# A change to a kernel

A Trainium2 kernel in Tile for eight cores. Each change is traced through the code before it is run; then its result is given, and at the end why.

## The inputs

From the reference program:

~~~python
kernel_name = 'mk_conv_attn_hybrid_d2_conv_nhwc256_r2_bd814d'
~~~

The reference program's inputs, by name, type and shape, before any split over the cores:

~~~text
x: bfloat16 [4, 32, 32, 128]
L0_conv_Wq: bfloat16 [128, 128]
L0_conv_Wk: bfloat16 [128, 128]
L0_conv_Wv: bfloat16 [128, 128]
L0_conv_w_lr: bfloat16 [128]
L0_conv_w_forget: bfloat16 [128]
L0_conv_w_eta: bfloat16 [128]
L0_conv_w1_0: bfloat16 [128, 256]
L0_conv_w2_0: bfloat16 [256, 128]
L0_conv_w1_1: bfloat16 [128, 256]
L0_conv_w2_1: bfloat16 [256, 128]
L1_attn_Wt: bfloat16 [128, 32]
L1_attn_Wx: bfloat16 [128, 32]
L1_attn_bh: bfloat16 [32]
L1_attn_Wa: bfloat16 [32, 1]
L1_attn_ba: bfloat16 [1]
L1_ffn_Wr: bfloat16 [128, 8]
L1_ffn_br: bfloat16 [8]
L1_ffn_ln_g: bfloat16 [8, 128]
L1_ffn_ln_b: bfloat16 [8, 128]
L1_ffn_W1: bfloat16 [8, 128, 512]
L1_ffn_b1: bfloat16 [8, 512]
L1_ffn_W2: bfloat16 [8, 512, 128]
L1_ffn_b2: bfloat16 [8, 128]
~~~

## The kernel

This version passes the check below. Parts that the changes do not touch are left out, as marked.

~~~python
import math
import ml_dtypes
import numpy as np
import concourse.bass as bass
from concourse import mybir
AF = mybir.ActivationFunctionType
ALU = mybir.AluOpType
AX = mybir.AxisListType
BF = mybir.dt.bfloat16
F32 = mybir.dt.float32
PSUM = bass.MemoryType.PSUM
GC1 = math.sqrt(2.0 / math.pi)
GA = 0.044715
NT = 32
# ... lines 15 to 17 left out
def _consts():
# ... lines 19 to 30 left out
    band = ((p[:, None] <= s[None, :]) & (s[None, :] <= p[:, None] + 31)).astype(np.float32)
# ... lines 32 to 41 left out
def kernel(tc, ins, outs):
    nc = tc.nc
    pe, ve, ac, gp, sp = nc.tensor, nc.vector, nc.scalar, nc.gpsimd, nc.sync
    half = nc.partition_id() % 2
    half_ve = half
# ... lines 47 to 53 stand in the diff
        n = in_.shape[0]
        if e not in ph_:
            ph_[e] = cst.tile([128, 8], F32, name="pw%d" % len(ph_))
            gp.memset(ph_[e][:], e)
        if pre is not None:
            ve.tensor_scalar(out, in_, pre[0], None, pre[1])
            in_ = out
        gp.tensor_tensor(out, in_, ph_[e][0:n, 0 : in_.shape[1]], ALU.pow)
    def mm(out, lhsT, rhs, start, stop, skip=False):
        return pe.matmul(out, lhsT, rhs, start=start, stop=stop, skip_group_check=skip)
    with tc.tile_pool(name="cst", bufs=1) as cst:
        eyef = cst.tile([128, 128], F32, name="eyef")
        eyeb = cst.tile([128, 128], BF, name="eyeb")
        band = cst.tile([128, 160], BF, name="band")
# ... lines 68 to 74 stand in the diff
        wq = cst.tile([128, 128], BF, name="wq")
        wv = cst.tile([128, 128], BF, name="wv")
        w10 = cst.tile([128, 256], BF, name="w10")
        a_w = cst.tile([128, 2, 128], BF, name="a_w")
# ... lines 79 to 81 left out
        dum = cst.tile([1, 4], F32, name="dum")
        ve.memset(dum[:], 0.0)
        ac.activation(dum[0:1, 0:1], dum[0:1, 1:2], AF.Gelu_apprx_tanh)
        sp.dma_start(out=xall[:, 0:4, :], in_=xv[:, 0:4, :])
        ac.dma_start(out=xall[:, 4:8, :], in_=xv[:, 4:8, :])
        gp.dma_start(out=eyeb[:], in_=cb_d[:, 0:128])
        sp.dma_start(out=g4[:], in_=cf_d[:, 0:128])
        ac.dma_start(out=wkx[:, 0:128], in_=ins["L0_conv_Wk"][:, :])
        for i, n in enumerate(("L0_conv_w_lr", "L0_conv_w_forget", "L0_conv_w_eta")):
            (sp, ac, gp)[i].dma_start(out=wkx[:, 128 + i : 129 + i], in_=ins[n].rearrange("(a b) -> a b", b=1))
        sp.dma_start(out=lg[:].rearrange("p a b -> p (a b)"), in_=cf_d[:, 128:640])
        ac.dma_start(out=wv[:], in_=ins["L0_conv_Wv"][:, :])
        sp.dma_start(out=ind[:].rearrange("p a b -> p (a b)"), in_=cf_d[:, 640:896])
        sp.dma_start(out=w10[:], in_=ins["L0_conv_w1_0"][:, :])
        sp.dma_start(out=a_w[:], in_=ins["L0_conv_w2_0"].rearrange("(c p) d -> p c d", p=128))
# ... lines 97 to 103 stand in the diff
        bh4 = cst.tile([128, 1], BF, name="bh4")
        wabd = cst.tile([128, 4], BF, name="wabd")
        w1 = cst.tile([128, 8, 512], BF, name="w1")
        w2 = cst.tile([128, 8, 4, 128], BF, name="w2")
        wr_b = cst.tile([128, 8], BF, name="wr_b")
        br_b = cst.tile([1, 8], BF, name="br_b")
        lngb = cst.tile([8, 2, 128], BF, name="lngb")
        b1r = cst.tile([32, 128], BF, name="b1r")
        b2r = cst.tile([8, 128], BF, name="b2r")
        onesr = cst.tile([1, 128], BF, name="onesr")
        gp.memset(wabd[:], 0.0)
        gp.memset(onesr[:], 1.0)
        loads = []
        ld = lambda o, i: loads.append((o, i))
        ld(xwin[:, 1:4, :], xf[bass.ds(half * 512 + 112, 384), :].rearrange("(g p) c -> p g c", p=128))
        ld(xwin[0:16, 0, :], xf[bass.ds(half * 496, 16), :])
        ld(xwin[16:128, 0, :], xf[bass.ds(half * 512, 112), :])
        ld(xwin[0:16, 4, :], xf[bass.ds(half * 512 + 496, 16), :])
        ld(xwin[16:32, 4, :], xf[bass.ds(half * 496 + 512, 16), :])
        ld(wq[:], ins["L0_conv_Wq"][:, :])
        ld(lngb[:, 0, :], ins["L1_ffn_ln_g"][:, :])
        ld(lngb[:, 1, :], ins["L1_ffn_ln_b"][:, :])
        ld(b1r[:], ins["L1_ffn_b1"].rearrange("e (c p) -> (e c) p", p=128))
# ... lines 127 to 134 stand in the diff
            ld(wabd[32 * g : 32 * g + 32, g : g + 1], ins["L1_attn_Wa"][:, :])
        ld(wr_b[:], ins["L1_ffn_Wr"][:, :])
        ld(br_b[:], ins["L1_ffn_br"].rearrange("(a b) -> a b", a=1))
        ld(b2r[:], ins["L1_ffn_b2"][:, :])
        for o, i in loads[0:6]:
            sp.dma_start(out=o, in_=i)
        del loads[0:6]
        for e in range(8):
            ld(w1[:, e, :], ins["L1_ffn_W1"][e, :, :])
            ld(w2[:, e, :, :], ins["L1_ffn_W2"][e, :, :].rearrange("(c p) d -> p c d", p=128))
# ... lines 145 to 149 left out
        gnsb = cst.tile([128, 2], F32, name="gnsb")
        coef = lambda n, w=32: cst.tile([128, w], F32, name=n)
        sT, omf, eta, bt, b2, rb, rb2, soe, ooe = (coef(n) for n in ("sT", "omf", "eta", "bt", "b2", "rb", "rb2", "soe", "ooe"))
        al, bpre = coef("al", 33), coef("bpre", 33)
        kbT = cst.tile([128, 1024], BF, name="kbT")
# ... lines 155 to 161 stand in the diff
        bT = cst.tile([128, 8], BF, name="bT")
        ks31 = cst.tile([64, 128], BF, name="ks31")
        qtok = cst.tile([128, 5, 128], BF, name="qtok")
        v32 = lambda t: t[:].rearrange("p (t i) -> p t i", i=32)
        bc = lambda c, a, n: c[:, a : a + n, None].to_broadcast([128, n, 32])
        with tc.tile_pool(name="su", bufs=1) as su, tc.tile_pool(name="sups", bufs=1, space=PSUM) as sups:
            st = su.tile([128, 2, 6], F32, name="st")
            pxt = []
            for h in range(2):
                p = sups.tile([128, 512], BF, name="pxt%d" % h)
                for j in range(4):
                    pe.transpose(p[:, 128 * j : 128 * j + 128], xall[:, 4 * h + j, :], eyeb[:])
                ve.bn_stats(st[:, h, :], p[:])
                pxt.append(p)
            mv = su.tile([128, 2], F32, name="mv")
# ... lines 177 to 281 left out
            wn = [128, 128, 128, 128, 32]
# ... lines 283 to 305 left out
        ET = mybir.EngineType
        with (
            tc.tile_pool(name="sc", bufs=1) as sc,
            tc.tile_pool(name="scps", bufs=1, space=PSUM) as scps,
            tc.manual_schedule(engines={ET.PE, ET.Activation, ET.DVE, ET.Pool}),
        ):
            gc = sc.tile([128, 8, 1024], BF, name="gc")
            hist = sc.tile([128, 8, 256], BF, name="hist")
            def tk(shape):
                return scps.tile(shape, F32, name="tk", tag="tk", bufs=3)
            def glp_piece(b):
# ... lines 317 to 322 left out
                def fin():
                    for c in range(2):
                        rw = slice(32 * c, 32 * c + 32)
# ... lines 326 to 350 left out
            A, B, D = a_w[:], b_w[:], d_w[:]
# ... lines 352 to 363 left out
            def pa_prefetch(pa, t):
# ... lines 365 to 369 left out
                for j in range(nh):
                    rows = 32 * ((t - 2) % 4 + 1) if j == nh - 1 else 128
# ... lines 372 to 375 left out
            def st_(shape, name, dt=BF, bufs=2):
                return sc.tile(shape, dt, name=name, tag=name, bufs=bufs)
# ... lines 378 to 388 left out
            U = {"A": flat(A), "B": B, "D": flat(D)}
            us = sc.tile([128, 256], F32, name="us", tag="us", bufs=2)
            ve.tensor_scalar(us[:], U["D"], ooe[:, 0:1], None, ALU.mult)
            vD = None
            for t in range(NT):
                tok = slice(32 * t, 32 * t + 32)
                last = t == NT - 1
                rs_ = (t + 1) % 8 == 0
# ... lines 397 to 402 left out
                p1 = scps.tile([128, 32], F32, name="ph", tag="ph", bufs=1)
# ... lines 404 to 406 left out
                h1 = st_([128, 32], "h1")
# ... lines 408 to 416 left out
                if last:
# ... lines 418 to 421 left out
                    fpre = sc.tile([128, 256], F32, name="fpre")
# ... lines 423 to 434 left out
                g1 = st_([128, 64], "g1")
# ... lines 436 to 441 left out
                p2 = scps.tile([128, 32], F32, name="ph", tag="ph", bufs=1)
# ... lines 443 to 475 left out
                p3 = scps.tile([128, 32], F32, name="ph", tag="ph", bufs=1)
# ... lines 477 to 503 left out
                td = tk([32, 128])
                mm(td[:], dh1[:], eyeb[:], True, True)
                dh1t = st_([32, 128], "dh1t")
                ac.activation(dh1t[:], td[:], AF.Copy)
                da0 = st_([64, 128], "da0", BF, 4)
                ve.tensor_tensor(da0[:], pd0[:], d0t[:], ALU.mult)
                for o, i in loads[2 * t : 2 * t + 2] if t < NT - 1 else loads[2 * t :]:
                    sp.dma_start(out=o, in_=i)
                for c in range(0 if last else 2):
                    sp.dma_start(
                        out=hist[32 * (t % 4) : 32 * (t % 4) + 32, t // 4, 128 * c : 128 * c + 128],
# ... lines 515 to 526 stand in the diff
                    mm(pgd[:, 128 * c : 128 * c + 128], gdh[:, 128 * c : 128 * c + 128], gdh[:, 256:384], True, True)
                for f in pre[len(pre) - late :] if late else []:
                    f()
# ... lines 530 to 552 stand in the diff
                tail = {}
                if not last:
                    if vD is None:
                        nvD = vds
                    else:
                        nvD = st_([128, 256], "vD", F32)
                        gp.tensor_tensor(nvD[:], vD[:], vds[:], ALU.add)
                    if rs_:
                        sc_ = st_([128, 256], "vD", F32)
                        gp.tensor_scalar(sc_[:], nvD[:], bpre[:, t + 1 : t + 2], 0.0, ALU.mult, ALU.add)
                        nvD = sc_
                    vD = nvD
                    us = st_([128, 256], "us", F32)
                    gp.tensor_scalar(us[:], new["D"][:], ooe[:, t + 1 : t + 2], 0.0, ALU.mult, ALU.add)
                    gp.tensor_tensor(us[:], us[:], vD[:], ALU.add)
                    for f in pool_extra[0:1]:
                        f()
                    del pool_extra[0:1]
                    if t == 10:
# ... lines 572 to 577 stand in the diff
                            mm(p[:, 256 * i + 128 * c : 256 * i + 128 * c + 128], new[n][:, 128 * c : 128 * c + 128], eyeb[:], True, True)
                    DT = st_([128, 256], "DT")
                    def Dtr(hold=hold, tr=tr):
                        hold["D"] = tk([128, 256])
                        tr(hold["D"], "D", 0)
                    def DTc(DT=DT, hold=hold, t=t, rs_=rs_):
                        if rs_:
                            ac.activation(DT[:], hold["D"][:], AF.Copy)
                        else:
                            ac.activation(DT[:], hold["D"][:], AF.Copy, scale=b2[:, t + 1 : t + 2])
# ... lines 588 to 590 left out
                    def Btr(tr=tr, hold=hold):
                        tr(hold["p"], "B", 1)
                    ABn = st_([128, 2, 256], "ABT")
                    def ABTc(ABn=ABn, hold=hold):
                        ac.activation(ABn[:].rearrange("p a b -> p (a b)"), hold["p"][:], AF.Copy)
# ... lines 596 to 599 left out
                        npiece += 1
                    pa = npa
                U = new
# ... lines 603 to 668 stand in the diff
                    mm(p[:], W[:, 128 * c : 128 * c + 128], src[:, a:b], True, True)
                    ac.activation(g[:, c, a:b], p[:], AF.Gelu_apprx_tanh)
            return g
# ... lines 672 to 745 stand in the diff
        def hadd(eng, r0, n):
            dst = sub_ap(H, r0 * (R + 1), [[R + 1, n], [32, 5], [1, 32]])
# ... lines 748 to 899 stand in the diff
~~~

## The check

Each version is built for the chip and then run in the instruction-level simulator with its race detector on. The run must end, and the outputs must be finite and agree with the reference within bounds. A version can fail by a data race, a semaphore race, a deadlock, NaN or inf, wrong values, a read of memory that it has not written, or a refusal by the build. The simulator fills memory that was never written with NaN and refuses most reads of bytes that still belong to an earlier tile. Tile gives a tile its slot at its first write; tiles of one tag take their slots in the order in which the code first writes them, while other ready work may be reordered; a deadlock over slots is found when the kernel is built.

## Change 1, to the kernel above

~~~diff
--- before.py
+++ after.py
@@ -47,7 +47,11 @@
     cf_np, cb_np, mk_np = _consts()
     cf_d = nc.inline_tensor(cf_np, "constf")
     cb_d = nc.inline_tensor(cb_np, "constb")
-    mk_d = nc.inline_tensor(mk_np, "constm")
+    mk_d = nc.inline_tensor(mk_np.astype(ml_dtypes.bfloat16), "constm")
+    hm_np = np.zeros((64, 2), np.float32)
+    hm_np[0:32, 0] = 1.0
+    hm_np[32:64, 1] = 1.0
+    hm_d = nc.inline_tensor(hm_np, "consth")
     xf = ins["x"].rearrange("b h w c -> (b h w) c")
     ph_ = {}
     def powr(out, in_, pre, e):
@@ -68,7 +72,7 @@
         g4 = cst.tile([128, 128], F32, name="g4")
         lg = cst.tile([128, 4, 128], F32, name="lg")
         ind = cst.tile([128, 8, 32], F32, name="ind")
-        maskt = cst.tile([128, 32, 4], F32, name="maskt")
+        maskt = cst.tile([128, 32, 4], BF, name="maskt")
         xall = cst.tile([128, 8, 128], BF, name="xall")
         xv = xf.rearrange("(j p) c -> p j c", p=128)
         wkx = cst.tile([128, 131], BF, name="wkx")
@@ -97,7 +101,8 @@
         sp.dma_start(out=b_w[:], in_=ins["L0_conv_w1_1"][:, :])
         sp.dma_start(out=d_w[:], in_=ins["L0_conv_w2_1"].rearrange("(c p) d -> p c d", p=128))
         gp.memset(glp[:], 0.0)
-        xown = cst.tile([128, 4, 128], BF, name="xown")
+        xown = cst.tile([128, 2, 2, 128], BF, name="xown")
+        xnat = cst.tile([128, 4, 128], BF, name="xnat")
         xwin = cst.tile([128, 5, 128], BF, name="xwin")
         wt4 = cst.tile([128, 32], BF, name="wt4")
         wx4 = cst.tile([128, 32], BF, name="wx4")
@@ -127,8 +132,12 @@
         ld(eyef[:], cf_d[:, 896:1024])
         ld(band[:], cb_d[:, 128:288])
         ld(maskt[:].rearrange("p a b -> p (a b)"), mk_d[bass.ds(half, 1), :, :].rearrange("a p f -> (a p) f"))
-        ld(xown[:], xf[bass.ds(half * 512, 512), :].rearrange("(p g) c -> p g c", g=4))
+        ld(xnat[:], xf[bass.ds(half * 512, 512), :].rearrange("(g p) c -> p g c", p=128))
+        for h in range(2):
+            ld(xown[:, h, :, :], xf[bass.ds(half * 512 + 256 * h, 256), :].rearrange("(p g) c -> p g c", g=2))
         ld(wt4[:], ins["L1_attn_Wt"][:, :])
+        hm = cst.tile([64, 1], F32, name="hm")
+        ld(hm[:], hm_d[:, bass.ds(half, 1)])
         ld(wx4[:], ins["L1_attn_Wx"][:, :])
         for g in range(4):
             ld(bh4[32 * g : 32 * g + 32, :], ins["L1_attn_bh"].rearrange("(a b) -> a b", b=1))
@@ -155,7 +164,7 @@
         kvbT = cst.tile([128, 1024], BF, name="kvbT")
         cc_ = cst.tile([128, 8, 32], F32, name="cc")
         c2 = cst.tile([128, 8, 32], F32, name="c2")
-        fw = cst.tile([128, 4, 256], BF, name="fw")
+        mine = [cst.tile([128, 2, 128], BF, name="mine%d" % i) for i in range(2)]
         fws = cst.tile([128, 4, 256], BF, name="fws")
         w1g = cst.tile([128, 8, 512], BF, name="w1g")
         gT = cst.tile([128, 8], F32, name="gT")
@@ -515,12 +524,16 @@
                         in_=da0[32 * c : 32 * c + 32, :],
                     )
                 new = {n: st_([128, 256], "w" + n) for n in "ABD"}
+                hc = bass.ds(half * 128, 128)
                 def upd(v, name):
                     w = new[name]
+                    if last:
+                        i = "0ABD".index(name)
+                        ve.scalar_tensor_tensor(w[:, 0:128], U[name][:, hc], ooe[:, t : t + 1], v[:, hc], ALU.mult, ALU.add)
+                        ve.tensor_scalar(mine[i // 2][:, i % 2, :], w[:, 0:128], bpre[:, 32:33], None, ALU.mult)
+                        return
                     ve.scalar_tensor_tensor(w[:], U[name], ooe[:, t : t + 1], v, ALU.mult, ALU.add)
-                    if last:
-                        ve.tensor_scalar(fw[:, 1 + "AB".index(name), :], w[:], bpre[:, 32:33], None, ALU.mult)
-                    elif rs_:
+                    if rs_:
                         ve.tensor_scalar(w[:], w[:], bpre[:, t + 1 : t + 2], None, ALU.mult)
                 pgd = tk([128, 256])
                 for c in range(2):
@@ -530,23 +543,24 @@
                 for c in range(2):
                     mm(vA[:, 128 * c : 128 * c + 128], g0t[:, 128 * c : 128 * c + 128], dh1t[:], t == 0 and c == 0, False, True)
                 upd(vA, "A")
-                vds = st_([128, 256], "vds", F32)
-                ac.activation(vds[:], pgd[:], AF.Copy)
-                gp.tensor_tensor(new["D"][:], us[:], vds[:], ALU.add)
-                if last:
-                    gp.tensor_scalar(fw[:, 3, :], new["D"][:], bpre[:, 32:33], 0.0, ALU.mult, ALU.add)
-                elif rs_:
+                if not last:
+                    vds = st_([128, 256], "vds", F32)
+                    ac.activation(vds[:], pgd[:], AF.Copy)
+                    gp.tensor_tensor(new["D"][:], us[:], vds[:], ALU.add)
+                if rs_ and not last:
                     gp.tensor_scalar(new["D"][:], new["D"][:], bpre[:, t + 1 : t + 2], 0.0, ALU.mult, ALU.add)
                 if last:
-                    for c in range(2):
-                        pfl = tk([128, 128])
-                        mm(pfl[:], ks31[32 * c : 32 * c + 32, :], da0[32 * c : 32 * c + 32, :], True, True)
-                        cs = slice(128 * c, 128 * c + 128)
-                        ve.tensor_tensor(fw[:, 0, cs], fpre[:, cs], pfl[:], ALU.add)
+                    pfl = tk([128, 128])
+                    mm(pfl[:], ks31[:], da0[:], True, True)
+                    ve.tensor_tensor(mine[0][:, 0, :], fpre[:, hc], pfl[:], ALU.add)
                 if not last:
                     mm(npa[:], da0[:], glp[:, t + 1].rearrange("p a b -> p (a b)"), False, True, True)
                 mm(vB, gdh[:, 384:512], hd[:], t == 0, False, True)
                 upd(vB, "B")
+                if last:
+                    wD = new["D"]
+                    ve.tensor_tensor(wD[:, 0:128], us[:, hc], pgd[:, hc], ALU.add)
+                    ve.tensor_scalar(mine[1][:, 1, :], wD[:, 0:128], bpre[:, 32:33], None, ALU.mult)
                 if rs_ and not last:
                     for v in (vA, vB):
                         ac.activation(v, v, AF.Copy, scale=bpre[:, t + 1 : t + 2])
@@ -572,6 +586,8 @@
                         gp.tensor_tensor(ks[:], ktok[:], cc_[:, :, 31:32].to_broadcast([128, 8, 128]), ALU.mult)
                         for c in range(2):
                             sp.dma_start(out=ks31[32 * c : 32 * c + 32, :], in_=ks[96:128, 7, :])
+                    if t == 14:
+                        gp.tensor_scalar(ks31[:], ks31[:], hm[:, 0:1], 0.0, ALU.mult, ALU.add)
                     hold = {}
                     def tr(p, n, i, new=new):
                         for c in range(2):
@@ -603,66 +619,94 @@
         rest(tc, nc, locals())
 def rest(tc, nc, L):
     pe, ve, ac, gp, sp = nc.tensor, nc.vector, nc.scalar, nc.gpsimd, nc.sync
+    ET = mybir.EngineType
     powr = L["powr"]
     mm, ins, outs, cst = L["mm"], L["ins"], L["outs"], L["cst"]
-    eyeb, eyef, fw, fws, gnsb = L["eyeb"], L["eyef"], L["fw"], L["fws"], L["gnsb"]
-    xown, xwin, wq = L["xown"], L["xwin"], L["wq"]
+    eyeb, eyef, mine, fws = L["eyeb"], L["eyef"], L["mine"], L["fws"]
+    xown, xnat, xwin = L["xown"], L["xnat"], L["xwin"]
+    w1, w1g, w2, gT, bT, dum = L["w1"], L["w1g"], L["w2"], L["gT"], L["bT"], L["dum"]
     NW = 544
-    with tc.tile_pool(name="r", bufs=1) as r, tc.tile_pool(name="rps", bufs=1, space=PSUM) as rps:
+    wn = [128, 128, 128, 128, 32]
+    f3 = lambda t: t.rearrange("p a b -> p (a b)")
+    with (
+        tc.tile_pool(name="r", bufs=1) as r,
+        tc.tile_pool(name="rps", bufs=1, space=PSUM) as rps,
+        tc.manual_schedule(engines={ET.PE}),
+    ):
         big = lambda shape=(128, 512), dt=F32: rps.tile(list(shape), dt, name="big", tag="big", bufs=4)
-        acc_ = lambda shape=(128, 512), dt=F32: rps.tile(list(shape), dt, name="acc_", tag="acc_", bufs=4)
-        f3 = lambda t: t.rearrange("p a b -> p (a b)")
-        mine = r.tile([128, 512], BF, name="mine")
-        every = r.tile([128, 8, 512], BF, name="every")
-        ve.tensor_copy(mine[:], f3(fw[:])[:, bass.ds(L["half_ve"] * 512, 512)])
-        wn = [128, 128, 128, 128, 32]
-        qtok = L["qtok"]
-        lngb, b1r, w1, w1g, gT, bT = L["lngb"], L["b1r"], L["w1"], L["w1g"], L["gT"], L["bT"]
+        acc_ = lambda shape=(128, 512), dt=F32: rps.tile(list(shape), dt, name="acc_", tag="acc_", bufs=3)
+        one = lambda shape=(128, 512), dt=F32: rps.tile(list(shape), dt, name="one", tag="one", bufs=1)
+        sb = lambda shape, name, dt=F32: r.tile(shape, dt, name=name)
+        every = [sb([128, 8, 2, 128], "every%d" % i, BF) for i in range(2)]
+        with tc.collective(replica_groups=[list(range(8))], shared_outs=[every[0][:], every[1][:]], sems=2) as col:
+            for i in range(2):
+                col.remote_dma_broadcast_einops(
+                    every[i][:].rearrange("p r a b -> p r (a b)"),
+                    f3(mine[i][:]),
+                    remote_sem=col.sems[i],
+                    repeat="R p f -> S p R f",
+                )
+            for i in range(2):
+                col.wait_inc(col.sems[i], 16, acquire=[every[i][:]])
         pgb = big([128, 2, 8], BF)
         for i in range(2):
-            pe.transpose(pgb[:, i, :], lngb[:, i, :], eyeb[0:8, 0:8])
+            pe.transpose(pgb[:, i, :], L["lngb"][:, i, :], eyeb[0:8, 0:8])
         ve.tensor_copy(gT[:], pgb[:, 0, :])
         ve.tensor_copy(bT[:], pgb[:, 1, :])
-        pb1 = big([128, 32], BF)
-        pe.transpose(pb1[:], b1r[:], eyeb[0:32, 0:32])
-        b1s = r.tile([128, 32], F32, name="b1s")
-        ve.tensor_copy(b1s[:], pb1[:])
         pqT = big([128, 1024], BF)
         for w in range(5):
             n = wn[w]
-            pe.transpose(pqT[:, 128 * w : 128 * w + n], qtok[0:n, w, :], eyeb[0:n, 0:n])
-        qT = r.tile([128, NW], BF, name="qT")
+            pe.transpose(pqT[:, 128 * w : 128 * w + n], L["qtok"][0:n, w, :], eyeb[0:n, 0:n])
+        qT = sb([128, NW], "qT", BF)
         ac.activation(qT[:], pqT[:, 0:NW], AF.Copy)
+        pb1 = big([128, 32], BF)
+        pe.transpose(pb1[:], L["b1r"][:], eyeb[0:32, 0:32])
+        b1s = sb([128, 32], "b1s")
+        ve.tensor_copy(b1s[:], pb1[:])
+        pbr = big([128, 8])
+        mm(pbr[:], L["onesr"][:], L["br_b"][:], True, True)
+        brs = sb([128, 8], "brs")
+        ve.tensor_copy(brs[:], pbr[:])
+        qeye = sb([128, 128], "qeye", BF)
+        ve.tensor_scalar(qeye[:], eyeb[:], 0.25, None, ALU.mult)
+        pXa = one([128, 2, 128])
+        pXb = acc_([128, 3, 128])
+        pN = [acc_([128, 2, 128]) for _ in range(2)]
+        pX = [pXa[:, 0, :], pXa[:, 1, :], pXb[:, 0, :], pXb[:, 1, :], pXb[0:32, 2, :]]
+        for w in range(5):
+            n = wn[w]
+            mm(pX[w], eyeb[0:n, 0:n], xwin[0:n, w, :], w in (0, 2), False, True)
+        for g in range(4):
+            mm(pN[g // 2][:, g % 2, :], eyeb[:], xnat[:, g, :], g % 2 == 0, False, True)
+        pbb = big([128, 32])
+        for e in range(8):
+            for c in range(4):
+                mm(pbb[:, 4 * e + c : 4 * e + c + 1], w1[:, e, 128 * c : 128 * c + 128], bT[:, e : e + 1], True, True)
+        b1f = sb([128, 32], "b1f")
+        ve.tensor_tensor(b1f[:], pbb[:], b1s[:], ALU.add)
         for e in range(8):
             ve.tensor_scalar(w1g[:, e, :], w1[:, e, :], gT[:, e : e + 1], None, ALU.mult)
-        wrf = r.tile([128, 8], F32, name="wrf")
+        wrf = sb([128, 8], "wrf")
         gp.tensor_copy(wrf[:], L["wr_b"][:])
-        pbr = big([128, 8])
-        mm(pbr[:], L["onesr"][:], L["br_b"][:], True, True)
-        brs = r.tile([128, 8], F32, name="brs")
-        ve.tensor_copy(brs[:], pbr[:])
-        qp = r.tile([128, 192], BF, name="qp")
+        qp = sb([128, 192], "qp", BF)
         gp.memset(qp[:], 0.0)
-        mv = r.tile([128, 5, 2], F32, name="mv2")
-        ve.memset(mv[:], 1.0)
-        qeye = r.tile([128, 128], BF, name="qeye")
-        ve.tensor_scalar(qeye[:], eyeb[:], 0.25, None, ALU.mult)
-        with tc.collective(replica_groups=[list(range(8))], shared_outs=[every[:]], sems=1) as col:
-            (recv,) = col.sems
-            col.remote_dma_broadcast_einops(every[:], mine[:], remote_sem=recv, repeat="R p f -> S p R f")
-            col.wait_inc(recv, 16, acquire=[every[:]])
+        mv = sb([128, 5, 2], "mv2")
+        gp.memset(mv[:], 1.0)
+        warm = big()
+        for i in range(8):
+            mm(warm[:], eyeb[:], w1[:, i % 8, :], True, True)
         def mean(i, eng):
-            pm = big([128, 256])
+            pm = big([128, 2, 128])
             for b in range(4):
-                mm(pm[:], qeye[:], every[:, 2 * b + i // 2, 256 * (i % 2) : 256 * (i % 2) + 256], b == 0, b == 3)
+                mm(pm[:], qeye[:], every[i // 2][:, 2 * b : 2 * b + 2, i % 2, :], b == 0, b == 3)
             if eng is ac:
-                ac.activation(fws[:, i, :], pm[:], AF.Copy)
+                ac.activation(fws[:, i, :], f3(pm[:]), AF.Copy)
             else:
-                ve.tensor_copy(fws[:, i, :], pm[:])
+                ve.tensor_copy(fws[:, i, :], f3(pm[:]))
             return fws[:, i, :]
         splits = [(0, 272), (272, 544)]
         def mlp_up(W, src, name):
-            g = r.tile([128, 2, NW], BF, name=name)
+            g = sb([128, 2, NW], name, BF)
             for a, b in splits:
                 for c in range(2):
                     p = big([128, 272])
@@ -672,74 +716,74 @@
         W10 = mean(0, ac)
         A = mean(1, ve)
         g0 = mlp_up(W10, qT, "mg0")
-        B = mean(2, ve)
-        h1 = r.tile([128, NW], BF, name="mh1")
+        h1 = sb([128, NW], "mh1", BF)
+        ph = []
         for a, b in splits:
             p = big([128, 272])
             mm(p[:], eyeb[:], qT[:, a:b], True, False)
+            ph.append(p)
+        B = mean(2, ve)
+        for (a, b), p in zip(splits, ph):
             for c in range(2):
                 mm(p[:], A[:, 128 * c : 128 * c + 128], g0[:, c, a:b], False, c == 1)
             ve.tensor_copy(h1[:, a:b], p[:])
         D = mean(3, ve)
         g1 = mlp_up(B, h1, "mg1")
-        dum = L["dum"]
         ac.activation(dum[0:1, 0:1], g1[0:1, 1, NW - 1 : NW], AF.Exp)
-        pX = acc_([128, 4, 128])
-        pX4 = acc_([32, 128])
-        pO = [acc_([128, 2, 128]) for _ in range(2)]
-        def tok_sum(dst, a, n, lhs_x, x_in, first, close):
-            mm(dst, lhs_x, x_in, first, False, True)
-            mm(dst, h1[:, a], eyeb[:], False, False, True)
+        wcol = [slice(128 * w, 128 * w + wn[w]) for w in range(5)]
+        ncol = [slice(16 + 128 * g, 144 + 128 * g) for g in range(4)]
+        for w in range(5):
+            mm(pX[w], h1[:, wcol[w]], eyeb[:], False, False, True)
+        for g in range(4):
+            mm(pN[g // 2][:, g % 2, :], h1[:, ncol[g]], eyeb[:], False, False, True)
+        dcol = lambda c: D[:, 128 * c : 128 * c + 128]
+        for w in range(5):
             for c in range(2):
-                mm(dst, g1[:, c, a], D[:, 128 * c : 128 * c + 128], False, close and c == 1, True)
-        for w in range(5):
-            n = wn[w]
-            dst = pX[:, w, :] if w < 4 else pX4[:]
-            tok_sum(dst, slice(128 * w, 128 * w + n), n, eyeb[0:n, 0:n], xwin[0:n, w, :], w in (0, 4), True)
+                mm(pX[w], g1[:, c, wcol[w]], dcol(c), False, c == 1, True)
         for g in range(4):
-            tok_sum(pO[g // 2][:, g % 2, :], slice(16 + g, 528, 4), 128, eyeb[:], xown[:, g, :], g % 2 == 0, False)
-        xlw = r.tile([128, 5, 128], BF, name="xlw")
-        st = r.tile([128, 5, 6], F32, name="st2")
-        rsd = r.tile([128, 5], F32, name="rsd")
-        nmr = r.tile([128, 5], F32, name="nmr")
-        pxl = big([128, 1024], BF)
-        for w in range(5):
-            n = wn[w]
-            src = pX[:, w, :] if w < 4 else pX4[:]
-            ve.bn_stats(st[0:n, w, :], src)
-        for w in range(5):
-            ve.bn_aggr(mv[0 : wn[w], w, :], st[0 : wn[w], w, :])
-        powr(rsd[:], f3(mv[:, :, 1:2]), (1e-5, ALU.add), -0.5)
-        ve.scalar_tensor_tensor(nmr[:], f3(mv[:, :, 0:1]), -1.0, rsd[:], ALU.mult, ALU.mult)
-        for w in range(5):
-            n = wn[w]
-            src = pX[:, w, :] if w < 4 else pX4[:]
-            if w in (1, 3):
-                ac.activation(xlw[0:n, w, :], src, AF.Identity, bias=nmr[0:n, w : w + 1], scale=rsd[0:n, w : w + 1])
+            for c in range(2):
+                mm(pN[g // 2][:, g % 2, :], g1[:, c, ncol[g]], dcol(c), False, False, True)
+        xlw = sb([128, 5, 128], "xlw", BF)
+        st = sb([128, 5, 6], "st2")
+        rsd = sb([128, 5], "rsd")
+        nmr = sb([128, 5], "nmr")
+        xlT = sb([128, NW], "xlT", BF)
+        for ws in ((0, 1), (2, 3, 4)):
+            for w in ws:
+                ve.bn_stats(st[0 : wn[w], w, :], pX[w])
+            for w in ws:
+                ve.bn_aggr(mv[0 : wn[w], w, :], st[0 : wn[w], w, :])
+            s = slice(ws[0], ws[-1] + 1)
+            powr(rsd[:, s], f3(mv[:, s, 1:2]), (1e-5, ALU.add), -0.5)
+        for ws in ((0, 1), (2, 3, 4)):
+            s = slice(ws[0], ws[-1] + 1)
+            ve.scalar_tensor_tensor(nmr[:, s], f3(mv[:, s, 0:1]), -1.0, rsd[:, s], ALU.mult, ALU.mult)
+            pxl = big([128, 1024], BF)
+            for w in ws:
+                n = wn[w]
+                if w in (1, 3):
+                    ac.activation(xlw[0:n, w, :], pX[w], AF.Identity, bias=nmr[0:n, w : w + 1], scale=rsd[0:n, w : w + 1])
+                else:
+                    ve.tensor_scalar(xlw[0:n, w, :], pX[w], mv[0:n, w, 0:1], rsd[0:n, w : w + 1], ALU.subtract, ALU.mult)
+                pe.transpose(pxl[:, 128 * w : 128 * w + n], xlw[0:n, w, :], eyeb[0:n, 0:n])
+            if ws[0] == 0:
+                ac.activation(xlT[:, 0:256], pxl[:, 0:256], AF.Copy)
             else:
-                ve.tensor_scalar(xlw[0:n, w, :], src, mv[0:n, w, 0:1], rsd[0:n, w : w + 1], ALU.subtract, ALU.mult)
-            pe.transpose(pxl[:, 128 * w : 128 * w + n], xlw[0:n, w, :], eyeb[0:n, 0:n])
-        xlT = r.tile([128, NW], BF, name="xlT")
-        ac.activation(xlT[:, 0:272], pxl[:, 0:272], AF.Copy)
-        ve.tensor_copy(xlT[:, 272:NW], pxl[:, 272:NW])
-        pbb = big([128, 32])
-        for e in range(8):
-            for c in range(4):
-                mm(pbb[:, 4 * e + c : 4 * e + c + 1], w1[:, e, 128 * c : 128 * c + 128], bT[:, e : e + 1], True, True)
-        b1f = r.tile([128, 32], F32, name="b1f")
-        ve.tensor_tensor(b1f[:], pbb[:], b1s[:], ALU.add)
+                ve.tensor_copy(xlT[:, 256:NW], pxl[:, 256:NW])
         pqa = big([128, 128])
         pka = big([128, 160])
         for g in range(4):
             mm(pqa[32 * g : 32 * g + 32, :], L["wt4"][:], xlT[:, 16 + 128 * g : 144 + 128 * g], True, True)
+        for g in range(4):
             mm(pka[32 * g : 32 * g + 32, :], L["wx4"][:], xlT[:, 128 * g : 128 * g + 160], True, True)
-        kk = r.tile([128, 160], BF, name="kk")
+        kk = sb([128, 160], "kk", BF)
         ve.tensor_scalar(qp[:, 31:159], pqa[:], L["bh4"][:, 0:1], None, ALU.add)
         ac.activation(kk[:], pka[:], AF.Copy)
         R = 192
-        H = r.tile([128, 32, R], BF, name="H")
-        T = r.tile([128, 32, 128], BF, name="T")
+        H = sb([128, 32, R], "H", BF)
+        T = sb([128, 32, 128], "T", BF)
         pe_ = big([128, 32, 4])
+        mm(f3(pe_[:]), eyeb[:], f3(L["maskt"][:]), True, False, True)
         def sub_ap(t, off, dims):
             a = t[:]
             return bass.AP(a.tensor, a.offset + off, [list(a.ap[0])] + dims)
@@ -748,152 +792,201 @@
             i0 = sub_ap(qp, r0, [[1, n], [32, 5], [1, 32]])
             i1 = sub_ap(kk, r0, [[1, n], [32, 5], [0, 32]])
             eng.tensor_tensor(dst, i0, i1, ALU.add)
-        with tc.manual_schedule(engines={mybir.EngineType.PE}):
-            for r0, n, eng in ((0, 2, ve), (2, 2, ve), (4, 4, ve), (8, 4, gp), (12, 4, ve), (16, 4, ve), (20, 4, gp), (24, 4, ve), (28, 4, ve)):
+        with tc.manual_schedule(engines={ET.Activation}):
+            for r0, n, eng in ((0, 2, ve), (2, 2, ve), (4, 4, gp), (8, 4, ve), (12, 4, ve), (16, 4, gp), (20, 4, ve), (24, 4, gp), (28, 4, ve)):
                 hadd(eng, r0, n)
                 ac.activation(T[:, r0 : r0 + n, :], H[:, r0 : r0 + n, 31:159], AF.Tanh)
                 for q in range(r0, r0 + n):
-                    mm(pe_[:, q, :], T[:, q, :], L["wabd"][:], True, True)
-            warm = big()
-            for _ in range(10):
-                mm(warm[:, 0:256], eyeb[:], T[:, 30:32, :].rearrange("p a b -> p (a b)"), True, True)
-            em = r.tile([128, 32, 4], F32, name="em")
-            ve.tensor_tensor(f3(em[:]), f3(pe_[:]), f3(L["maskt"][:]), ALU.add)
-            mx = r.tile([128, 4], F32, name="mx")
-            ve.reduce_max(mx[:], em[:].rearrange("p r g -> p g r"), AX.X)
-            ve.tensor_tensor(em[:], em[:], mx[:, None, :].to_broadcast([128, 32, 4]), ALU.subtract)
-            exs = r.tile([128, 32, 4], F32, name="exs")
-            ac.activation(f3(exs[:]), f3(em[:]), AF.Exp)
-            ac.activation(dum[0:1, 1:2], exs[0:1, 0, 0:1], AF.Gelu)
-            sm = r.tile([128, 4], F32, name="sm")
-            ve.reduce_sum(sm[:], exs[:].rearrange("p r g -> p g r"), AX.X)
-            rsm = r.tile([128, 4], F32, name="rsm")
-            ve.reciprocal(rsm[:], sm[:])
-            aw = r.tile([128, 4, 32], BF, name="aw")
-            ve.tensor_tensor(aw[:], exs[:].rearrange("p r g -> p g r"), rsm[:, :, None].to_broadcast([128, 4, 32]), ALU.mult)
-            st3 = r.tile([128, 4, 6], F32, name="st3")
-            mv3 = r.tile([128, 4, 2], F32, name="mv3")
-            bandv = L["band"][:].rearrange("p (a b) -> p a b", b=32)
-            for h in range(2):
-                ad = r.tile([128, 2, 5, 32], BF, name="ad", tag="ad", bufs=2)
-                ve.tensor_tensor(
-                    ad[:],
-                    aw[:, 2 * h : 2 * h + 2, None, :].to_broadcast([128, 2, 5, 32]),
-                    bandv[:, None, :, :].to_broadcast([128, 2, 5, 32]),
-                    ALU.mult,
-                )
-                adf = ad[:].rearrange("p g a b -> p g (a b)")
-                pat = big([128, 2, 128], BF)
-                pat2 = big([32, 2, 128], BF)
-                for g in range(2):
-                    pe.transpose(pat[:, g, :], adf[:, g, 0:128], eyeb[:])
-                    pe.transpose(pat2[:, g, :], adf[:, g, 128:160], eyeb[:])
-                at = r.tile([128, 2, 128], BF, name="at", tag="at", bufs=2)
-                at2 = r.tile([32, 2, 128], BF, name="at2", tag="at2", bufs=2)
-                ac.activation(at[:], pat[:], AF.Copy)
-                ve.tensor_copy(at2[:], pat2[:])
-                for G in range(4):
-                    for g in range(2):
-                        w = 2 * h + g
-                        dst = pO[G // 2][32 * w : 32 * w + 32, G % 2, :]
-                        mm(dst, at[:, g, G::4], xlw[:, w, :], False, False, True)
-                        mm(dst, at2[:, g, G::4], xlw[0:32, w + 1, :], False, True, True)
-            warm = big()
-            for _ in range(12):
-                mm(warm[:, 0:256], eyeb[:], at[:].rearrange("p a b -> p (a b)"), True, True)
-            for G in range(4):
-                ve.bn_stats(st3[:, G, :], pO[G // 2][:, G % 2, :])
-            for G in range(4):
+                    mm(pe_[:, q, :], T[:, q, :], L["wabd"][:], False, q == 31, True)
+        pP = one([128, 4, 128])
+        pcol = [slice(16 + 256 * (i // 2) + i % 2, 16 + 256 * (i // 2) + 256, 2) for i in range(4)]
+        for i in range(4):
+            mm(pP[:, i, :], eyeb[:], xown[:, i // 2, i % 2, :], i == 0, False, True)
+            mm(pP[:, i, :], h1[:, pcol[i]], eyeb[:], False, False, True)
+            for c in range(2):
+                mm(pP[:, i, :], g1[:, c, pcol[i]], dcol(c), False, False, True)
+        mx = sb([128, 4], "mx")
+        ve.reduce_max(mx[:], pe_[:].rearrange("p r g -> p g r"), AX.X)
+        em = sb([128, 32, 4], "em")
+        ve.tensor_tensor(em[:], pe_[:], mx[:, None, :].to_broadcast([128, 32, 4]), ALU.subtract)
+        exs = sb([128, 32, 4], "exs")
+        ac.activation(f3(exs[:]), f3(em[:]), AF.Exp)
+        ac.activation(dum[0:1, 1:2], exs[0:1, 0, 0:1], AF.Gelu)
+        sm = sb([128, 4], "sm")
+        ve.reduce_sum(sm[:], exs[:].rearrange("p r g -> p g r"), AX.X)
+        rsm = sb([128, 4], "rsm")
+        ve.reciprocal(rsm[:], sm[:])
+        bandv = L["band"][:].rearrange("p (a b) -> p a b", b=32)
+        ats = []
+        for g in range(4):
+            ad = sb([128, 5, 32], "ad%d" % g, BF)
+            ve.scalar_tensor_tensor(
+                ad[:], exs[:, None, :, g].to_broadcast([128, 5, 32]), rsm[:, g : g + 1], bandv, ALU.mult, ALU.mult
+            )
+            pat = big([128, 128], BF)
+            pat2 = big([32, 128], BF)
+            pe.transpose(pat[:], f3(ad[:])[:, 0:128], eyeb[:])
+            pe.transpose(pat2[:], f3(ad[:])[:, 128:160], eyeb[:])
+            at = sb([128, 128], "at%d" % g, BF)
+            at2 = sb([32, 128], "at2%d" % g, BF)
+            ac.activation(at[:], pat[:], AF.Copy)
+            ve.tensor_copy(at2[:], pat2[:])
+            ats.append((at, at2))
+            if g:
+                attend(mm, pN, ats, xlw, g - 1)
+        attend(mm, pN, ats, xlw, 3)
+        st3 = sb([128, 4, 6], "st3")
+        mv3 = sb([128, 4, 2], "mv3")
+        r12 = sb([128, 4], "r12")
+        r1 = sb([128, 4], "r1")
+        t12 = sb([128, 4], "t12")
+        ir2 = sb([128, 4], "ir2")
+        nm3 = sb([128, 4], "nm3")
+        for h in range(2):
+            s = slice(2 * h, 2 * h + 2)
+            for G in (2 * h, 2 * h + 1):
+                ve.bn_stats(st3[:, G, :], pN[h][:, G % 2, :])
+            for G in (2 * h, 2 * h + 1):
                 ve.bn_aggr(mv3[:, G, :], st3[:, G, :])
-            var = f3(mv3[:, :, 1:2])
-            r12 = r.tile([128, 4], F32, name="r12")
-            r1 = r.tile([128, 4], F32, name="r1")
-            t12 = r.tile([128, 4], F32, name="t12")
-            ir2 = r.tile([128, 4], F32, name="ir2")
-            ve.tensor_scalar(t12[:], var, 1.0 + 1e-5, 1e-10, ALU.mult, ALU.add)
-            powr(r12[:], t12[:], None, -0.5)
-            powr(r1[:], var, (1e-5, ALU.add), -0.5)
-            ve.tensor_tensor(ir2[:], t12[:], r12[:], ALU.mult)
-            xn = r.tile([128, 4, 128], F32, name="xn")
-            x3 = r.tile([128, 4, 128], F32, name="x3")
-            xnTb = r.tile([128, 512], BF, name="xnTb")
-            xnTf = r.tile([128, 512], F32, name="xnTf")
-            for h in range(2):
-                pxn = big([128, 256])
-                for g in range(2):
-                    G = 2 * h + g
-                    ve.tensor_scalar(xn[:, G, :], pO[h][:, g, :], mv3[:, G, 0:1], r12[:, G : G + 1], ALU.subtract, ALU.mult)
-                    pe.transpose(pxn[:, 128 * g : 128 * g + 128], xn[:, G, :], eyef[:])
-                ac.activation(xnTb[:, 256 * h : 256 * h + 256], pxn[:], AF.Copy)
-                ve.tensor_copy(xnTf[:, 256 * h : 256 * h + 256], pxn[:])
-            for h in range(2):
-                ve.tensor_copy(x3[:, 2 * h : 2 * h + 2, :], pO[h][:])
-            ve.tensor_tensor(ir2[:], ir2[:], r1[:], ALU.mult)
-            w2 = L["w2"]
-            acc = x3
-            omine = [r.tile([128, 2, 128], BF, name="omine%d" % i) for i in range(2)]
-            we = r.tile([128, 4, 8], F32, name="we")
-            def up(e, c):
-                p = big([128, 512])
-                mm(p[:], w1g[:, e, 128 * c : 128 * c + 128], xnTb[:], True, True)
-                h = r.tile([128, 512], BF, name="h", tag="h", bufs=8)
-                ac.activation(h[:], p[:], AF.Gelu, bias=b1f[:, 4 * e + c : 4 * e + c + 1])
-                return h
-            with tc.manual_schedule(engines={mybir.EngineType.Activation}):
-                hs = [up(0, c) for c in range(4)]
-                plg = acc_([128, 4, 8])
-                for g in range(4):
-                    mm(plg[:, g, :], xnTf[:, 128 * g : 128 * g + 128], wrf[:], True, True)
-                lo = r.tile([128, 4, 8], F32, name="lo")
-                ve.tensor_tensor(lo[:], plg[:], ir2[:, :, None].to_broadcast([128, 4, 8]), ALU.mult)
-                ve.tensor_tensor(lo[:], lo[:], brs[:, None, :].to_broadcast([128, 4, 8]), ALU.add)
-                m8 = r.tile([128, 4, 8], F32, name="m8")
-                for g in range(4):
-                    ve.max(m8[:, g, :], lo[:, g, :])
-                mid = r.tile([128, 4], F32, name="mid")
-                ve.tensor_tensor(mid[:], f3(m8[:, :, 0:1]), f3(m8[:, :, 1:2]), ALU.add)
-                u = r.tile([128, 4, 8], F32, name="u")
-                ve.scalar_tensor_tensor(u[:], mid[:, :, None].to_broadcast([128, 4, 8]), -0.5, lo[:], ALU.mult, ALU.add)
-                sel = r.tile([128, 4, 8], F32, name="sel")
-                ve.tensor_tensor(sel[:], lo[:], m8[:, :, 1:2].to_broadcast([128, 4, 8]), ALU.is_ge)
-                weT = r.tile([8, 512], BF, name="weT")
+            ve.tensor_scalar(t12[:, s], f3(mv3[:, s, 1:2]), 1.0 + 1e-5, 1e-10, ALU.mult, ALU.add)
+            powr(r12[:, s], t12[:, s], None, -0.5)
+        for w in range(4):
+            for g in range(2):
+                dst = pP[64 * (w % 2) : 64 * (w % 2) + 64, 2 * (w // 2) + g, :]
+                mm(dst, ats[w][0][:, g::2], xlw[:, w, :], False, False, True)
+                mm(dst, ats[w][1][:, g::2], xlw[0:32, w + 1, :], False, False, True)
+        xn = sb([128, 4, 128], "xn")
+        xnTb = sb([128, 512], "xnTb", BF)
+        xnTf = sb([128, 512], "xnTf")
+        for h in range(2):
+            s = slice(2 * h, 2 * h + 2)
+            pxn = big([128, 256])
+            ve.scalar_tensor_tensor(nm3[:, s], f3(mv3[:, s, 0:1]), -1.0, r12[:, s], ALU.mult, ALU.mult)
+            for g in range(2):
+                G = 2 * h + g
+                if g == 1:
+                    ac.activation(xn[:, G, :], pN[h][:, g, :], AF.Identity, bias=nm3[:, G : G + 1], scale=r12[:, G : G + 1])
+                else:
+                    ve.tensor_scalar(xn[:, G, :], pN[h][:, g, :], mv3[:, G, 0:1], r12[:, G : G + 1], ALU.subtract, ALU.mult)
+                pe.transpose(pxn[:, 128 * g : 128 * g + 128], xn[:, G, :], eyef[:])
+            ac.activation(xnTb[:, 256 * h : 256 * h + 256], pxn[:], AF.Copy)
+            ve.tensor_copy(xnTf[:, 256 * h : 256 * h + 256], pxn[:])
+        powr(r1[:], f3(mv3[:, :, 1:2]), (1e-5, ALU.add), -0.5)
+        ve.tensor_tensor(ir2[:], t12[:], r12[:], ALU.mult)
+        ve.tensor_tensor(ir2[:], ir2[:], r1[:], ALU.mult)
+        omine = [sb([128, 2, 128], "omine%d" % i, BF) for i in range(2)]
+        allo = [sb([128, 8, 256], "allo%d" % i, BF) for i in range(2)]
+        of = outs[0].rearrange("b h w c -> (b h w c)").rearrange("(r h p f) -> h p r f", r=8, h=2, p=128)
+        weP = sb([128, 4, 8], "weP")
+        parts = [(0, 384), (384, 512)]
+        rows = [[slice(0, 128), slice(0, 128), slice(0, 64), slice(0, 64)], [None, None, slice(64, 128), slice(64, 128)]]
+        def up(k, e, c):
+            a, b = parts[k]
+            p = big([128, 512])
+            mm(p[:, 0 : b - a], w1g[:, e, 128 * c : 128 * c + 128], xnTb[:, a:b], True, True)
+            h = r.tile([128, b - a], BF, name="h", tag="h%d" % k, bufs=8)
+            ac.activation(h[:], p[:, 0 : b - a], AF.Gelu, bias=b1f[:, 4 * e + c : 4 * e + c + 1])
+            return h
+        def down(k, e, c, h, po):
+            first = c == 0
+            for i in range(4):
+                rw = rows[k][i]
+                if rw is None:
+                    continue
+                cols = slice(256 * (i // 2) + i % 2, 256 * (i // 2) + 256, 2) if k == 0 and i < 2 else slice(i % 2 + (256 if k == 0 else 0), None, 2)
+                mm(po[rw, i, :], h[:, cols], w2[:, e, c, :], first and i == (0, 2)[k], c == 3, True)
+        with tc.manual_schedule(engines={ET.Activation}):
+            hs = [up(0, 0, c) for c in range(4)]
+            plg = acc_([128, 4, 8])
+            for g in range(4):
+                mm(plg[:, g, :], xnTf[:, 128 * g : 128 * g + 128], wrf[:], True, True)
+            lo = sb([128, 4, 8], "lo")
+            ve.tensor_tensor(lo[:], plg[:], ir2[:, :, None].to_broadcast([128, 4, 8]), ALU.mult)
+            ve.tensor_tensor(lo[:], lo[:], brs[:, None, :].to_broadcast([128, 4, 8]), ALU.add)
+            m8 = sb([128, 4, 8], "m8")
+            for g in range(4):
+                ve.max(m8[:, g, :], lo[:, g, :])
+            mid = sb([128, 4], "mid")
+            ve.tensor_tensor(mid[:], f3(m8[:, :, 0:1]), f3(m8[:, :, 1:2]), ALU.add)
+            u = sb([128, 4, 8], "u")
+            ve.scalar_tensor_tensor(u[:], mid[:, :, None].to_broadcast([128, 4, 8]), -0.5, lo[:], ALU.mult, ALU.add)
+            sel = sb([128, 4, 8], "sel")
+            ve.tensor_tensor(sel[:], lo[:], m8[:, :, 1:2].to_broadcast([128, 4, 8]), ALU.is_ge)
+            we = sb([128, 4, 8], "we")
+            weTf = sb([8, 512], "weTf")
+            weT = sb([8, 512], "weT", BF)
+            acc = None
+            accB = None
+            def gather(k, e, po, acc):
+                nacc = r.tile([128, 4, 128], F32, name="acc", tag="acc", bufs=2)
+                for i in range(4):
+                    rw = rows[k][i]
+                    if rw is None:
+                        continue
+                    dst = omine[i // 2][rw, i % 2, :] if e == 7 else nacc[rw, i, :]
+                    if acc is None:
+                        ve.tensor_scalar(dst, po[rw, i, :], weP[rw, i, e : e + 1], None, ALU.mult)
+                    else:
+                        ve.scalar_tensor_tensor(dst, po[rw, i, :], weP[rw, i, e : e + 1], acc[rw, i, :], ALU.mult, ALU.add)
+                return nacc
+            for k in range(2):
                 for e in range(8):
                     nhs = []
                     po = acc_([128, 4, 128])
                     for c in range(4):
                         if e < 7:
-                            nhs.append(up(e + 1, c))
-                        if e == 0 and c == 1:
+                            nhs.append(up(k, e + 1, c))
+                        elif k == 0:
+                            nhs.append(up(1, 0, c))
+                        if k == 0 and e == 0 and c == 3:
                             ac.activation(f3(u[:]), f3(u[:]), AF.Tanh)
                             ve.tensor_scalar(u[:], u[:], 0.5, 0.5, ALU.mult, ALU.add)
                             ve.tensor_tensor(we[:], u[:], sel[:], ALU.mult)
-                        for g in range(4):
-                            mm(po[:, g, :], hs[c][:, 128 * g : 128 * g + 128], w2[:, e, c, :], c == 0 and g == 0, c == 3, True)
-                    if e == 1:
-                        pwt = acc_([8, 512])
-                        for g in range(4):
-                            mm(pwt[:, 128 * g : 128 * g + 128], we[:, g, :], eyef[:], True, True)
-                        ve.tensor_copy(weT[:], pwt[:])
-                    if e == 2:
-                        pb2 = acc_([128, 4, 128])
-                        for g in range(4):
-                            mm(pb2[:, g, :], weT[:, 128 * g : 128 * g + 128], L["b2r"][:], True, True)
+                        down(k, e, c, hs[c], po)
+                        if k == 0 and e == 1 and c == 1:
+                            pwt = big([8, 512])
+                            for g in range(4):
+                                mm(pwt[:, 128 * g : 128 * g + 128], we[:, g, :], eyef[:], True, True)
+                            ve.tensor_copy(weTf[:], pwt[:])
+                            ve.tensor_copy(weT[:], weTf[:])
+                        if k == 0 and e == 1 and c == 3:
+                            pwp = big([128, 4, 8])
+                            for i in range(4):
+                                cols = slice(256 * (i // 2) + i % 2, 256 * (i // 2) + 256, 2)
+                                mm(pwp[:, i, :], weTf[:, cols], eyef[0:8, 0:8], True, True)
+                            ve.tensor_copy(weP[:], pwp[:])
+                            acc = gather(0, 0, po0, None)
+                    if k == 0 and e == 2:
+                        for i in range(4):
+                            cols = slice(256 * (i // 2) + i % 2, 256 * (i // 2) + 256, 2)
+                            mm(pP[:, i, :], weT[:, cols], L["b2r"][:], False, True, True)
                         na = r.tile([128, 4, 128], F32, name="acc", tag="acc", bufs=2)
-                        ve.tensor_tensor(na[:], pb2[:], acc[:], ALU.add)
+                        ve.tensor_tensor(na[:, 0:2, :], pP[:, 0:2, :], acc[:, 0:2, :], ALU.add)
+                        ve.tensor_tensor(na[0:64, 2:4, :], pP[0:64, 2:4, :], acc[0:64, 2:4, :], ALU.add)
+                        accB = sb([128, 4, 128], "accB")
+                        ve.tensor_copy(accB[64:128, 2:4, :], pP[64:128, 2:4, :])
                         acc = na
-                    nacc = r.tile([128, 4, 128], F32, name="acc", tag="acc", bufs=2)
-                    for g in range(4):
-                        dst = omine[g // 2][:, g % 2, :] if e == 7 else nacc[:, g, :]
-                        ve.scalar_tensor_tensor(dst, po[:, g, :], we[:, g, e : e + 1], acc[:, g, :], ALU.mult, ALU.add)
-                    acc = nacc
+                    if k == 0 and e == 0:
+                        po0 = po
+                    else:
+                        acc = gather(k, e, po, acc)
                     hs = nhs
-        allo = [r.tile([128, 8, 256], BF, name="allo%d" % i) for i in range(2)]
-        of = outs[0].rearrange("b h w c -> (b h w c)").rearrange("(r p f) -> p r f", r=8, p=128)
-        with tc.collective(replica_groups=[list(range(8))], shared_outs=[allo[0][:], allo[1][:]], sems=2) as col:
-            for i in range(2):
-                col.remote_dma_broadcast_einops(allo[i][:], f3(omine[i][:]), remote_sem=col.sems[i], repeat="R p f -> S p R f")
-            for i in range(2):
-                col.wait_inc(col.sems[i], 16, acquire=[allo[i][:]])
-        for i in range(2):
-            for k, eng in ((0, sp), (1, ac)):
-                eng.dma_start(out=of[:, 4 * k : 4 * k + 4, 256 * i : 256 * i + 256], in_=allo[i][:, 4 * k : 4 * k + 4, :])
+                acc = accB
+                spans = [[(0, slice(0, 128)), (1, slice(0, 64))], [(1, slice(64, 128))]][k]
+                touched = [allo[i][rw, :, :] for i, rw in spans]
+                with tc.collective(replica_groups=[list(range(8))], shared_outs=touched, sems=1) as col:
+                    for i, rw in spans:
+                        col.remote_dma_broadcast_einops(
+                            allo[i][rw, :, :], f3(omine[i][rw, :, :]), remote_sem=col.sems[0], repeat="R p f -> S p R f"
+                        )
+                    col.wait_inc(col.sems[0], 16 * len(spans), acquire=touched)
+                for i, rw in spans:
+                    if k == 0:
+                        sp.dma_start(out=of[i, rw, :, :], in_=allo[i][rw, :, :])
+                    else:
+                        for j in range(2):
+                            sp.dma_start(out=of[i, rw, 4 * j : 4 * j + 4, :], in_=allo[i][rw, 4 * j : 4 * j + 4, :])
+def attend(mm, pN, ats, xlw, w):
+    dst = pN[w // 2][:, w % 2, :]
+    mm(dst, ats[w][0][:], xlw[:, w, :], False, False, True)
+    mm(dst, ats[w][1][:], xlw[0:32, w + 1, :], False, True, True)
~~~

### Trace

1. The hunks, in order.
   - Constants: `mk_d` becomes bf16; `hm_d` [64,2] is new.
   - `maskt` becomes BF.
   - `xown` becomes [128,2,2,128]; `xnat` [128,4,128] is new.
   - `loads` gains `xnat`, a second `xown` load and `hm`.
   - `fw` gives way to `mine`, two [128,2,128] tiles.
   - `upd` and the last-step code compute only this core's 128 columns, through `hc`.
   - At t == 14, `ks31` is scaled by `hm`.
   - `rest`: two weight exchanges; PSUM tags `big` 4, `acc_` 3, `one` 1; residual sums `pX`, `pN` and `pP`; mask folded into `pe_`; expert MLP in two token parts, each with its own collective and output DMA.

2. Are the new loads all issued, and before their use? Six entries go out first and are deleted. The rest start at `lngb` 0 and 1, `b1r` 2, `eyef` 3, `band` 4, `maskt` 5, `xnat` 6, `xown` 7 and 8, `wt4` 9, `hm` 10. With `wx4`, four `bh4`, four `wabd`, three small ones and sixteen weights the list has 39 entries. `loads[2 * t : 2 * t + 2]` issues `hm` at t=5 and the last entry at t=19. The `gp` read of `hm` is at t=14, after the DMA into `ks31` at t=10, so both operands have writers earlier in the code. Closed.

3. Does masking `ks31` select the right half? `hm_np[0:32,0]=1` and `hm_np[32:64,1]=1`. For half 0, rows 32..63 become zero, so `mm(pfl[:], ks31[:], da0[:])` sums 64 rows of which only chunk 0 counts. That equals the old c=0 product; half 1 gives c=1. K=64 starts at partition 0 in both operands, and the zeros multiply finite `da0`. Closed.

4. Is every byte of `mine` written? `"0ABD".index` gives A→1, so `mine[0][:,1]`; B→2, so `mine[1][:,0]`. D goes by its own line to `mine[1][:,1]`, and `pfl` writes `mine[0][:,0]`. At t=31 `U` is `new` of t=30, a full 256 columns, and `us` of t=30 already contains `vD`, so `us + pgd` is the old sum without its copy. `w[:,0:128]` is the only part of `new` written, and later uses sit under `if not last`. The scalar_tensor_tensor ops read one PSUM tensor each, which VectorE allows. Closed.

5. Can the last step block on `tk`, with three slots and in-order PE and DVE? `td`, `pgd` and `pfl` fit in three slots. DVE order is A update, `pfl` add, B update, then the `pgd` read; PE order is `pgd`, vA, `pfl`, vB. Neither waits backward. `late` pieces between them have bodies left out; the removed second `pfl` only lowers demand.

6. The weight exchange: two sems, one broadcast each, wait 16 each, the same shape as the old output exchange. `mean` reads `every[i // 2][:, 2 * b : 2 * b + 2, i % 2, :]`, [128,2,128] for ranks 2b and 2b+1, thus half 0 then half 1, into 256 columns. i=0..3 gives W10, A, B, D, matching step 4. Closed.

7. PSUM banks: 4+3+1 = 8 banks of 2 KiB; the largest tile is 1024 bf16 or 512 fp32. `acc_` order is `pXb`, `pN[0]`, `pN[1]`, `plg`, `po` e0, `po` e1, `po` e2. `plg` takes `pXb`'s slot, freed once `xlw` is made; e0 and e1 take the `pN` slots, freed after `xn`; e2 takes `plg`'s. `po0` is held until `gather(0, 0, po0, None)` at e=1, c=3, and e3 needs its slot only later. `one`: `pP` follows `pXa`, whose last reader is the w=0,1 `xlw`, which PE transposes before the tanh loop. No cycle.

8. Do start flags destroy sums? The Trainium skill's PSUM page says `first_mm` clears the written bits of the whole bank over the quadrants written, and a later matmul without it overwrites where a bit is clear.
   - `pXa` starts at w=0, `pXb` at w=2; w=1, 3 and 4 find clear bits in their own columns.
   - `pN` starts at g=0 and g=2, `pP` at i=0 only.
   - `po` for k=0 starts at i=0 over all partitions; for k=1 at i=2 on partitions 64..127, exactly the quadrants used.
   - `pe_` starts with the mask over all 128 columns, and each q adds four columns.

   All accumulate as meant.

9. Could the mask through the identity matmul make NaN? A zero weight times -inf would. The mask values sit in left-out lines of `_consts`; a finite value survives bf16 and the later max subtraction. Nothing printed shows an infinity.

10. Token orders. `xown` puts token 256h+2p+g at partition p. `pcol` for i=3 is 273 to 528 step 2, 128 columns. The attention of window w=3, g=1 goes to `pP[64:128, 3, :]` from columns 1::2; token 384+t has p=64+t//2. This agrees. `ncol` and `xnat` are natural order, agreeing with `xnTb`, `plg` and `we`; `weP` and `weT[:, cols]` convert to the pair order. `of` with f=256 holds two tokens per partition. Closed.

11. Expert parts. k=0 covers tokens 0..383: i=0,1 full, i=2,3 on rows 0:64, with `slice(i % 2 + 256, None, 2)` giving 64 columns of 384. k=1 gives 64 of 128 into rows 64:128. `h0` and `h1` have eight slots each: `up(e+2, c)` reuses the slot of h(e,c), whose `down` precedes it. At e=7 of k=0 the `h1` tiles for k=1 are made, and `hs = nhs` carries them over. Tag `h1` differs from the name `mh1`. Closed.

12. Are unwritten rows of `acc` read? `na` writes `[:,0:2]` and `[0:64,2:4]`; `accB` writes `[64:128,2:4]`. `gather` reads `acc[rw, i]` with the same rows per k. At e=7 `nacc` is never written, and `acc = accB` replaces it before k=1. `weP` is written just before the first `gather`. Closed.

13. ACT order against PE: at e=0, c=3 the Tanh on `u` follows the e=1 ups; its input comes from `plg`, issued before any `down`. `pwt` needs `we`, then `pwp` needs `weTf`; DVE supplies both, and the big slots they take are freed by earlier Gelus. No circular wait.

14. Output collectives. k=0 sends two broadcasts on one sem and waits 32, the full total, so no partial count is trusted. k=1 sends one and waits 16. Rows of `allo[1]` are 0:64, then 64:128, disjoint, so k=1 arrivals cannot touch bytes that k=0's output DMA reads. How the collective places its instructions inside a manual schedule is not printed; nothing printed shows a wait that depends on k=1 work.

15. New attention operand: `exs[:, None, :, g].to_broadcast([128,5,32])` has shape [128,1,32] before broadcast; `rsm[:, g : g + 1]` is a per-partition scalar, and all are SBUF at partition 0. H columns 31:159 of row q are covered by its written q..q+159. Closed.

16. Weighing: no certain fault is found. The riskiest new access is `po[rw, i, :]` with shared start flags across partial rows, closed by `first and i == (0, 2)[k]`. Residual doubt lies in the split collectives inside the manual schedules and in the unseen mask value. The forecast is a pass.

Verdict before the run: it passes the check (chance of passing: 77 in 100).

### Result

The version passed the check.

## Why change 1 passed

A near version read memory that it had not written, or went out of bounds:

~~~text
concourse.bass_interp.WorkerFailure: Worker process crashed during simulation: 1 (exit code 1), 2 (exit code 1), 3 (exit code 1), 4 (exit code 1), 5 (exit code 1), 6 (exit code 1), 7 (exit code 1), 8 (exit code 1)
Worker 1 raised RuntimeError: Attempt to read data for sbuf tensor weP_5272 (id: 1192) accessed memory that's uninitialized
(The other workers' errors are in this exception's `raised`, and on stderr.)
~~~

From that version to this one:

~~~diff
--- before.py
+++ after.py
@@ -918,4 +918,16 @@
             acc = None
             accB = None
+            def gather(k, e, po, acc):
+                nacc = r.tile([128, 4, 128], F32, name="acc", tag="acc", bufs=2)
+                for i in range(4):
+                    rw = rows[k][i]
+                    if rw is None:
+                        continue
+                    dst = omine[i // 2][rw, i % 2, :] if e == 7 else nacc[rw, i, :]
+                    if acc is None:
+                        ve.tensor_scalar(dst, po[rw, i, :], weP[rw, i, e : e + 1], None, ALU.mult)
+                    else:
+                        ve.scalar_tensor_tensor(dst, po[rw, i, :], weP[rw, i, e : e + 1], acc[rw, i, :], ALU.mult, ALU.add)
+                return nacc
             for k in range(2):
                 for e in range(8):
@@ -944,4 +956,5 @@
                                 mm(pwp[:, i, :], weTf[:, cols], eyef[0:8, 0:8], True, True)
                             ve.tensor_copy(weP[:], pwp[:])
+                            acc = gather(0, 0, po0, None)
                     if k == 0 and e == 2:
                         for i in range(4):
@@ -954,15 +967,8 @@
                         ve.tensor_copy(accB[64:128, 2:4, :], pP[64:128, 2:4, :])
                         acc = na
-                    nacc = r.tile([128, 4, 128], F32, name="acc", tag="acc", bufs=2)
-                    for i in range(4):
-                        rw = rows[k][i]
-                        if rw is None:
-                            continue
-                        dst = omine[i // 2][rw, i % 2, :] if e == 7 else nacc[rw, i, :]
-                        if acc is None:
-                            ve.tensor_scalar(dst, po[rw, i, :], weP[rw, i, e : e + 1], None, ALU.mult)
-                        else:
-                            ve.scalar_tensor_tensor(dst, po[rw, i, :], weP[rw, i, e : e + 1], acc[rw, i, :], ALU.mult, ALU.add)
-                    acc = nacc
+                    if k == 0 and e == 0:
+                        po0 = po
+                    else:
+                        acc = gather(k, e, po, acc)
                     hs = nhs
                 acc = accB
~~~

The weakest place is the delayed routing weights. `we` is transposed into `weTf` and then `weP` only at `k == 0 and e == 1`, in the c=1 and c=3 trips, while expert 0's product `po` is ready one expert earlier.

The near version ran its scaling loop at the end of every e. At e=0 its `ve.tensor_scalar(dst, po[rw, i, :], weP[rw, i, e : e + 1], None, ALU.mult)` stood before any write of `weP`. The message names exactly that tensor, `weP_5272`, as uninitialized.

The deciding rule is the checker's: a `ve` instruction may not read memory never written. Tile derives dependencies from the order of accesses in the code, so a read placed before the write does not wait for it.

This version saves `po0 = po` at e=0 and calls `acc = gather(0, 0, po0, None)` right after `ve.tensor_copy(weP[:], pwp[:])`. That copy fills all of `weP`.

Holding `po0` is affordable. `acc_` has three slots: `plg` reuses that of `pXb`, e0 and e1 reuse those of `pN`, e2 that of `plg`. Expert 3 is the first to need e0's slot, after the delayed gather. The accumulator still starts before `na` reads it at e=2.

On a chip. No chip run of this version is shown, and a pass in the simulator leaves that open.

The trace in hindsight. Step 12 decided it: "`weP` is written just before the first `gather`", the very read that broke the near version. Step 7 supplies the other half, that `po0` can wait through e=1 in a three-slot tag. Step 16 names the start flags as the riskiest access, while the near run points to `weP`.

Recounted and right: 39 queued loads in the printed lines, with `hm` at t=5, 64 columns of 384, a total of 32 for two broadcasts.

Step 5 on the `late` pieces and step 9 on the mask value rest on left-out lines. The pass settles, for the simulator, step 9's NaN doubt and step 14's about collectives in manual schedules.

To carry over. When a loop body uses a value that a later trip of the same unrolled loop first writes, check that every read stands after the write in code order, and that no later tile needs the slot of the operand kept waiting before then.
